# A change to a kernel

A Trainium2 kernel in raw Bass. Each change is traced through the code before it is run; then its result is given, and at the end why.

## The inputs

From the reference program:

~~~python
kernel_name = 'mk_conv_preact_d2_conv_nchw256_c097e9'
~~~

The reference program's inputs, by name, type and shape:

~~~text
x: float32 [4, 256, 64, 64]
L0_conv_cfc: float32 [256, 2]
L0_conv_theta_w: float32 [128, 256]
L0_conv_theta_b: float32 [128]
L0_conv_phi_w: float32 [128, 256]
L0_conv_phi_b: float32 [128]
L0_conv_g_w: float32 [128, 256]
L0_conv_g_b: float32 [128]
L0_conv_out_w: float32 [256, 128]
L0_conv_out_b: float32 [256]
L1_conv_w_qkv: float32 [768, 256]
L1_conv_w_out: float32 [256, 256]
L1_conv_b_out: float32 [256]
L1_conv_g: float32 [256]
~~~

## The kernel

This version passes the check below. Parts that the changes do not touch are left out, as marked.

~~~python
from contextlib import ExitStack
import concourse.bass as bass
from concourse import mybir
ALU = mybir.AluOpType
ACT = mybir.ActivationFunctionType
F32 = mybir.dt.float32
F32R = mybir.dt.float32r
AX = mybir.AxisListType
P = 128
N, C, L = 4, 256, 4096
KT = C // P
CH = C // 2
CK = 512
NCK = L // CK
QT = CK // P
NQ = 4
QW = L // NQ
JQ = QW // P
JT = L // P
GROUPS = 32
GC = C // GROUPS
EPS_GN = 1e-5
EPS_STD = 1e-5
EPS_LN = 1e-5
HEADS, DH = 8, 32
C_CFC0, C_CFC1, C_THB, C_PHB, C_GB, C_OUTB, C_BOUT, C_LNG = 0, 2, 4, 5, 6, 7, 9, 11
N_PAR = 13
def nonlocal_block(nc, x, par, wth, wph, wg, wout, x1):
    ctx = ExitStack()
    with ctx:
        def sb(name, shape, dt=F32):
            return ctx.enter_context(nc.sbuf_tensor(name, shape, dt))
        def sem(name):
            return ctx.enter_context(nc.semaphore(name))
# ... lines 35 to 57 left out
        tick = sb("tick", [P, 3])
        bst = sb("bst", [P, KT, NCK, 6])
        mv = sb("mv", [P, KT, 2])
# ... lines 61 to 68 left out
        psA = ctx.enter_context(nc.psum_tensor("psA", [P, 2, 2 * CK], F32))
        psT = ctx.enter_context(nc.psum_tensor("psT", [P, 3, CK], F32))
        psO = ctx.enter_context(nc.psum_tensor("psO", [P, CK], F32))
        w_loaded = sem("w_loaded")
        x_loaded = sem("x_loaded")
# ... lines 74 to 79 left out
        step = sem("step")
# ... lines 81 to 105 left out
        A_IMG = NCK + NCK * QT * NQ
        def a_idx(n, b, t, c):
            return n * A_IMG + NCK + b * (QT * NQ) + t * NQ + c
        T_STAGE = JT + 1 + KT + 1
        T_IMG = 2 + NCK * T_STAGE - 2
        T_INV, T_OUT, T_TH = JT, JT + 1, JT + 1 + KT
        assert T_STAGE % 3 == 0 and T_IMG % 3 == 0
        def t_base(n, b):
            late = 1 if isinstance(b, int) and b == NCK - 1 else 0
            return n * T_IMG + 2 + b * T_STAGE - late
        def t_slot(e, k):
            return (2 + k - e) % 3
        def cell(par, t, q):
            return probs[:, (t * NQ + q) if par == 0 else (q * NQ + t), :]
# ... lines 120 to 123 left out
        def _(sp):
            for dst, src in ((wth_s[:], wth.rearrange("(k p) o -> p k o", p=P)),
                             (wph_s[:], wph.rearrange("(k p) o -> p k o", p=P)),
                             (wg_s[:], wg.rearrange("(k p) o -> p k o", p=P)),
                             (wout_s[:], wout[:, :]), (pr[:], par[:, :])):
                sp.dma_start(dst, src).then_inc(w_loaded, 16)
            def stage(n, b, has_th):
                sp.wait_ge(res_free, 16 * (n * NCK + b + 1))
                sp.dma_start(res[:], x_v[n, :, :, bass.ds(b * CK, CK)]).then_inc(res_loaded, 16)
                if has_th:
                    sp.wait_ge(t_ready, n * T_IMG + b * T_STAGE + 2)
                    sp.dma_start(sq[:], x_v[n, :, :, bass.ds((b + 2) * CK, CK)]).then_inc(sq_loaded, 16)
                sp.wait_ge(t_used, t_base(n, b) + T_TH)
                sp.dma_start(x1_v[n, :, :, bass.ds(b * CK, CK)], res[:]).then_inc(res_free, 16)
            with sp.Fori(0, N) as n:
                for k in range(KT):
                    sp.dma_start(xs[:, k, :], x_v[n, :, k, :]).then_inc(x_loaded, 16)
                sp.dma_start(sq[:], x_v[n, :, :, 0:CK]).then_inc(sq_loaded, 16)
                sp.wait_ge(t_ready, n * T_IMG + 1)
                sp.dma_start(sq[:], x_v[n, :, :, CK:2 * CK]).then_inc(sq_loaded, 16)
                with sp.Fori(0, (NCK - 2) // 2) as pair:
                    for e in range(2):
                        stage(n, pair * 2 + e, True)
                stage(n, NCK - 2, False)
                stage(n, NCK - 1, False)
            sp.wait_ge(res_free, 16 * (N * NCK + 1))
        @block.gpsimd
        def _(pool):
            pool.memset(ident[:], 0.0).then_inc(const_step, 1)
            pool.memset(ones[:], 1.0).then_inc(consts, 1)
            pool.memset(tick[:], 0.0).then_inc(res_free, 16)
            pool.memset(grp[:], 1.0 / GC).then_inc(const_step, 1)
            pool.wait_ge(const_step, 2)
            pool.affine_select(out=ident[:], in_=ident[:], compare_op=ALU.not_equal, fill=1.0, base=0,
                               pattern=[[-1, P]], channel_multiplier=1).then_inc(consts, 1)
            gv = grp[:].rearrange("p (a c) -> p a c", c=GC)
            pool.affine_select(out=gv, in_=gv, compare_op=ALU.is_ge, fill=0.0, base=0,
                               pattern=[[-GC, P // GC], [0, GC]], channel_multiplier=1).then_inc(const_step, 1)
            pool.wait_ge(const_step, 3)
            pool.affine_select(out=gv, in_=gv, compare_op=ALU.is_ge, fill=0.0, base=GC - 1,
                               pattern=[[GC, P // GC], [0, GC]], channel_multiplier=-1).then_inc(consts, 1)
            def carry(i):
                pool.tensor_tensor(tick[:, i:i + 1], ab[:, 0, 0:1], ab[:, 0, 0:1], ALU.add)
            def s_block(n, b):
                pool.wait_ge(sq_loaded, 16 * (n * NCK + b + 1))
                carry(0)
                for k in range(KT):
                    ins = pool.tensor_scalar(sq[:, k, :], sq[:, k, :], ab[:, 0, k:k + 1], ab[:, 1, k:k + 1],
                                             ALU.mult, ALU.add)
                ins.then_inc(sq_ready, 1)
            def stage(n, b, has_th):
                pool.wait_ge(res_loaded, 16 * (n * NCK + b + 1))
                carry(2)
                for k in range(KT):
                    ins = pool.tensor_scalar(res[:, k, :], res[:, k, :], ab[:, 2, k:k + 1], ab[:, 1, k:k + 1],
                                             ALU.mult, ALU.add)
                ins.then_inc(res_ready, 1)
                if has_th:
                    s_block(n, b + 2)
            with pool.Fori(0, N) as n:
                pool.wait_ge(ab_ready, n + 1)
                s_block(n, 0)
                s_block(n, 1)
                with pool.Fori(0, (NCK - 2) // 2) as pair:
                    for e in range(2):
                        stage(n, pair * 2 + e, True)
                stage(n, NCK - 2, False)
                stage(n, NCK - 1, False)
# ... lines 192 to 195 left out
            def three_pass(out, lh, ll, rh, rl, start, stop):
                pe.matmul(out, lh, rh, start=start, stop=False)
                pe.matmul(out, ll, rh, start=False, stop=False)
                return pe.matmul(out, lh, rl, start=False, stop=stop)
            def theta(n, b, idx, slot):
                pe.wait_ge(sq_ready, n * NCK + b + 1)
                if idx is not None:
                    pe.wait_ge(t_used, idx - 2)
                for k in range(KT):
                    ins = pe.matmul(psT[:, slot, :], wth_s[:, k, :], sq[:, k, :], start=(k == 0), stop=(k == KT - 1))
                ins.then_inc(t_ready, 1)
            def scores(n, b, t, c):
                pe.wait_ge(a_used, a_idx(n, b, t, c) - 1)
                for h in range(2):
                    cols = slice(c * QW + h * CK, c * QW + (h + 1) * CK)
                    q = slice(t * P, (t + 1) * P)
                    ins = three_pass(psA[:, c % 2, h * CK:(h + 1) * CK], th_h[:, q], th_l[:, q],
                                     phi_h[:, cols], phi_l[:, cols], True, True)
                ins.then_inc(scored, 1)
            def turn(n, b, e, par, j):
                base = t_base(n, b)
                if j % JQ == 0:
                    pe.wait_ge(exped, (n * NCK + b + 1) * QT * NQ - NQ + j // JQ + 1)
                pe.wait_ge(t_used, base + max(j - 2, -1))
                for t in range(QT):
                    ins = pe.transpose(psT[:, t_slot(e, j), t * P:(t + 1) * P],
                                       cell(par, t, j // JQ)[:, (j % JQ) * P:(j % JQ + 1) * P], ident[:])
                ins.then_inc(t_ready, 1)
            def weigh(n, b, j):
                pe.wait_ge(t_used, t_base(n, b) + j + 1)
                s = j % 4
                ins = three_pass(psO[:, :], gT_h[:, j, :], gT_l[:, j, :], pT_h[:, s, :], pT_l[:, s, :],
                                 j == 0, j == JT - 1)
                if j == JT - 1:
                    ins.then_inc(pv_done, 1)
# ... lines 231 to 298 left out
            def exp(n, b, par, t, c):
                if c == 0:
                    act.wait_ge(negmax, (n * NCK + b) * QT + t + 1)
                act.activation(cell(par, t, c), cell(par, t, c), ACT.Exp, bias=nm[:, t:t + 1],
                               accum_out=den[:, par, t, c:c + 1]).then_inc(exped, 1)
            def theta_h(n, idx, slot):
                act.wait_ge(t_ready, idx + 1)
                act.activation(th_h[:], psT[:, slot, :], ACT.Identity,
                               bias=pr[:, C_THB:C_THB + 1]).then_inc(thh_ready, 1)
            def prob_h(n, b, e, j):
                act.wait_ge(t_ready, t_base(n, b) + j + 1)
                act.activation(pT_h[:, j % 4, :], psT[:, t_slot(e, j), :], ACT.Copy).then_inc(pTh_ready, 1)
# ... lines 311 to 367 left out
        def _(dve):
            def evac(n, b, par, t, c):
                dve.wait_ge(scored, (n * NCK + b) * QT * NQ + t * NQ + c + 1)
                dve.tensor_scalar(cell(par, t, c), psA[:, c % 2, :], 1.0, None, ALU.mult, ALU.max,
                                  accum_out=mx[:, t, c:c + 1]).then_inc(a_used, 1)
            def neg_max(n, b, t):
                dve.wait_ge(a_used, a_idx(n, b, t, NQ))
                dve.tensor_reduce(nm[:, t:t + 1], mx[:, t, :], AX.X, ALU.max, negate=True).then_inc(negmax, 1)
            def low(out, ps, bias, high):
                if bias is None:
                    return dve.tensor_tensor(out, ps, high.bitcast(F32), ALU.subtract)
                return dve.scalar_tensor_tensor(out=out, in0=ps, scalar=bias, in1=high.bitcast(F32),
                                                op0=ALU.add, op1=ALU.subtract)
            def theta_l(n, b, slot):
                dve.wait_ge(thh_ready, n * NCK + b + 1)
                low(th_l[:], psT[:, slot, :], pr[:, C_THB:C_THB + 1], th_h[:]).then_inc(t_used, 1)
            def prob_l(n, b, e, j):
                dve.wait_ge(pTh_ready, (n * NCK + b) * JT + j + 1)
                low(pT_l[:, j % 4, :], psT[:, t_slot(e, j), :], None, pT_h[:, j % 4, :]).then_inc(t_used, 1)
            def inverse_sums(n, b, par):
                dve.wait_ge(exped, (n * NCK + b + 1) * QT * NQ)
                dve.tensor_reduce(dsum[:, 0, :], den[:, par, :, :], AX.X, ALU.add).then_inc(sums, 1)
                dve.wait_ge(sums, (n * NCK + b) * 2 + 1)
                dve.reciprocal(dsum[:, 1, :], dsum[:, 0, :]).then_inc(sums, 1)
                dve.wait_ge(sums, (n * NCK + b) * 2 + 2)
                for t in range(QT):
                    ins = dve.tensor_scalar(dg[:, t, :], ident[:], dsum[:, 1, t:t + 1], None, ALU.mult)
                ins.then_inc(dg_ready, 1)
            def stage(n, b, e, par, has_a, has_th):
# ... lines 397 to 411 left out
                dve.wait_ge(rb_ready, n * NCK + b + 1)
                dve.tensor_tensor(o_n[:], psO[:], rb[:], ALU.mult).then_inc(t_used, 1)
                if has_a:
                    for c in range(1, NQ):
# ... lines 416 to 418 left out
                for k in range(KT):
                    dve.wait_ge(t_ready, t_base(n, b) + T_OUT + k + 1)
                    dve.scalar_tensor_tensor(out=res[:, k, :], in0=psT[:, t_slot(e, T_OUT + k), :],
                                             scalar=pr[:, C_OUTB + k:C_OUTB + k + 1], in1=res[:, k, :],
                                             op0=ALU.add, op1=ALU.add).then_inc(t_used, 1)
                if has_th:
                    theta_l(n, b + 2, t_slot(e, T_TH))
            dve.wait_ge(consts, 3)
            dve.wait_ge(w_loaded, 80)
            with dve.Fori(0, N) as n:
                count = [0]
                def link(ins, wait=True):
                    count[0] += 1
                    ins.then_inc(step, 1)
                    if wait:
                        dve.wait_ge(step, n * STEPS + count[0])
                tt, ts_ = dve.tensor_tensor, dve.tensor_scalar
                dve.wait_ge(x_loaded, 32 * (n + 1))
                for k in range(KT):
                    for c in range(NCK):
# ... lines 439 to 476 left out
                def s_chunk(c):
                    cols = slice(c * CK, (c + 1) * CK)
                    ts_(xs[:, 1, cols], xs[:, 1, cols], ab[:, 0, 1:2], ab[:, 1, 1:2],
                        ALU.mult, ALU.add).then_inc(s1_ready, 1)
                s_chunk(0)
                s_chunk(1)
# ... lines 483 to 506 left out
def linear_attention_block(nc, x1, par, wqkv, wout, y):
    ctx = ExitStack()
    with ctx:
        def sb(name, shape, dt=F32):
            return ctx.enter_context(nc.sbuf_tensor("l1_" + name, shape, dt))
        def sem(name):
            return ctx.enter_context(nc.semaphore("l1_" + name))
        xb = sb("xb", [P, 2, KT, L])
# ... lines 515 to 531 left out
        ident = sb("ident", [P, P])
        omean = sb("omean", [P, P])
        grp = sb("grp", [P, P])
        tick = sb("tick", [P, 1])
        bst = sb("bst", [P, KT, NCK, 6])
        mv = sb("mv", [P, KT, 2])
        me = sb("me", [P, 2, KT])
# ... lines 539 to 541 left out
        epsc = sb("epsc", [P, 1])
# ... lines 543 to 547 left out
        room = vT[:].rearrange("p j c -> p (j c)")
        sqr = room[:, 0:4 * CK].rearrange("p (a o c) -> p a o c", a=2, o=KT)
        zb = room[:, 4 * CK:8 * CK].rearrange("p (a o c) -> p a o c", a=2, o=KT)
        ssq = room[:, 8 * CK:10 * CK].rearrange("p (a c) -> p a c", a=2)
        std = room[:, 10 * CK:12 * CK].rearrange("p (a c) -> p a c", a=2)
        rstd = room[:, 12 * CK:13 * CK]
        ps = ctx.enter_context(nc.psum_tensor("l1_ps", [P, 8, CK], F32))
        w_loaded = sem("w_loaded")
        x_loaded = [sem("x_loaded0"), sem("x_loaded1")]
        y_stored = sem("y_stored")
# ... lines 558 to 560 left out
        wl_ready = sem("wl_ready")
        b_mean = sem("b_mean")
        bc_ready = sem("bc_ready")
        step = sem("step")
        root = sem("root")
        gp_done = sem("gp_done")
        t_normed = sem("t_normed")
# ... lines 568 to 586 left out
        m_step = sem("m_step")
        m_mm = sem("m_mm")
        y_mm = sem("y_mm")
        sq_ready = sem("sq_ready")
        ss_ready = sem("ss_ready")
        var_mm = sem("var_mm")
        std_ready = sem("std_ready")
        rstd_ready = sem("rstd_ready")
        z_ready = sem("z_ready")
        y_ready = sem("y_ready")
        NP = NCK * 2
        NS = NCK * KT
        x1_v = x1.rearrange("n (k p) l -> n p k l", p=P)
        y_v = y.rearrange("n (k p) l -> n p k l", p=P)
        def chunk(c):
            return bass.ds(c * CK, CK)
        block = ctx.enter_context(nc.Block())
        @block.sync
        def _(sp):
            for dst, src in ((wf, wqkv.rearrange("(k p) o -> p k o", p=P)),
                             (wo[:], wout.rearrange("(k p) o -> p k o", p=P)), (pr[:], par[:, :])):
                sp.dma_start(dst, src).then_inc(w_loaded, 16)
            for n in range(2):
                for k in range(KT):
                    sp.dma_start(xb[:, n, k, :], x1_v[n, :, k, :]).then_inc(x_loaded[n], 16)
            for n in range(2, N):
                sp.wait_ge(y_stored, 16 * NCK * (n - 1))
                for k in range(KT):
                    sp.dma_start(xb[:, n % 2, k, :], x1_v[n, :, k, :]).then_inc(x_loaded[n % 2], 16)
            sp.wait_ge(y_stored, 16 * NCK * N)
        @block.gpsimd
        def _(pool):
            pool.memset(ident[:], 0.0).then_inc(const_step, 1)
            pool.memset(grp[:], 1.0 / GC).then_inc(const_step, 1)
            pool.memset(omean[:], 1.0 / C).then_inc(consts, 1)
            pool.memset(epsc[:], EPS_LN).then_inc(consts, 1)
            pool.memset(cm[:], 0.0).then_inc(consts, 1)
            pool.wait_ge(const_step, 2)
            pool.affine_select(out=ident[:], in_=ident[:], compare_op=ALU.not_equal, fill=1.0, base=0,
                               pattern=[[-1, P]], channel_multiplier=1).then_inc(consts, 1)
            gv = grp[:].rearrange("p (a c) -> p a c", c=GC)
            pool.affine_select(out=gv, in_=gv, compare_op=ALU.is_ge, fill=0.0, base=0,
                               pattern=[[-GC, P // GC], [0, GC]], channel_multiplier=1).then_inc(const_step, 1)
            pool.wait_ge(const_step, 3)
            pool.affine_select(out=gv, in_=gv, compare_op=ALU.is_ge, fill=0.0, base=GC - 1,
                               pattern=[[GC, P // GC], [0, GC]], channel_multiplier=-1).then_inc(consts, 1)
            def t_low(n, c, buf):
                pool.wait_ge(th_ready, n * NCK + c + 1)
                pool.tensor_tensor(t_l[:, buf, :, :], tf[:], t_h[:, buf, :, :].bitcast(F32),
                                   ALU.subtract).then_inc(tl_ready, 1)
            def q_norm(n, c, h):
                pool.wait_ge(q_inv, n * NP + c * 2 + h + 1)
                v = qs[:, h, :, :].rearrange("p t (a d) -> p (t a) d", d=DH)
                pool.tensor_tensor(v, v, rq[:, h, 2, :].unsqueeze(2).to_broadcast([P, 2 * HEADS, DH]),
                                   ALU.mult).then_inc(q_normed, 1)
            def chunk_qkv(n, c, buf, more):
                q_norm(n, c, 0)
                if more:
                    t_low(n, c + 1, 1 - buf)
                q_norm(n, c, 1)
            with pool.Fori(0, N) as n:
                t_low(n, 0, 0)
                with pool.Fori(0, NCK // 2 - 1) as pair:
                    for e in range(2):
                        chunk_qkv(n, pair * 2 + e, e, True)
                chunk_qkv(n, NCK - 2, 0, True)
                chunk_qkv(n, NCK - 1, 1, False)
                with pool.Fori(0, NCK // 2) as pair:
                    for e in range(2):
                        pool.wait_ge(sq_ready, n * NCK + pair * 2 + e + 1)
                        pool.tensor_tensor(ssq[:, e, :], sqr[:, e, 0, :], sqr[:, e, 1, :],
                                           ALU.add).then_inc(ss_ready, 1)
        @block.tensor
        def _(pe):
# ... lines 661 to 666 left out
            pe.wait_ge(wh_ready, KT)
            pe.wait_ge(wl_ready, KT)
            def qv(n, c, buf, h, first):
                if not first:
                    pe.wait_ge(v_copied, n * NP + c * 2 + h - 1)
                for t in range(2):
                    at = slice((2 * h + t) * P, (2 * h + t + 1) * P)
                    for k in range(KT):
                        for i, (a, b) in enumerate(((t_h, wh), (t_l, wh), (t_h, wl))):
                            ins = pe.matmul(ps[:, 2 * h + t, :], a[:, buf, k, at], b[:, k, 0:2 * C],
                                            start=(k == 0 and i == 0), stop=(k == KT - 1 and i == 2))
                ins.then_inc(qv_mm, 1)
            def k_proj(n, c, buf, o, first):
                if not first:
                    pe.wait_ge(k_copied, n * NS + c * KT + o - 1)
                w = slice((4 + o) * P, (5 + o) * P)
                for k in range(KT):
                    for i, (a, b) in enumerate(((wh, t_h), (wl, t_h), (wh, t_l))):
                        ins = pe.matmul(ps[:, 4 + o, :], a[:, k, w], b[:, buf, k, :],
                                        start=(k == 0 and i == 0), stop=(k == KT - 1 and i == 2))
                ins.then_inc(k_mm, 1)
            def q_turn(n, c, h, first):
                pe.wait_ge(q_normed, n * NP + c * 2 + h + 1)
                if not first:
                    pe.wait_ge(q_copied, n * NP + c * 2 + h - 1)
                for o in range(KT):
                    for t in range(2):
                        ins = pe.transpose(ps[:, 6 + h, (2 * o + t) * P:(2 * o + t + 1) * P],
                                           qs[:, h, t, o * P:(o + 1) * P], ident[:])
                ins.then_inc(q_turned, 1)
            def chunk_qkv(n, c, buf, first, second=False):
                pe.wait_ge(tl_ready, n * NCK + c + 1)
                pe.wait_ge(th_ready, n * NCK + c + 1)
                qv(n, c, buf, 0, first)
                if not first:
                    q_turn(n, c - 1, 1, second)
                k_proj(n, c, buf, 0, first)
                qv(n, c, buf, 1, first)
                q_turn(n, c, 0, first)
                k_proj(n, c, buf, 1, first)
            def k_turn(n, c, o, first):
                pe.wait_ge(k_exped, n * NS + c * KT + o + 1)
                if not first:
                    pe.wait_ge(kT_ready, n * NS + c * KT + o - 1)
                for t in range(QT):
                    ins = pe.transpose(ps[:, 4 + o, t * P:(t + 1) * P], ke[:, o, t * P:(t + 1) * P], ident[:])
                ins.then_inc(k_turned, 1)
            def context(n, c, o, start, stop):
                pe.wait_ge(kT_ready, n * NS + c * KT + o + 1)
                for t in range(QT):
                    ins = pe.matmul(ps[:, 6 + o, 0:P], kT[:, o, t * P:(t + 1) * P],
                                    vT[:, c * QT + t, o * P:(o + 1) * P],
                                    start=(start and t == 0), stop=(stop and t == QT - 1),
                                    skip_group_check=True)
                ins.then_inc(ctx_mm, 1)
            def y_prod(n, c, par, first):
                if not first:
                    pe.wait_ge(z_ready, n * NCK + c - 1)
                for o in range(KT):
                    for g in range(KT):
                        ins = pe.matmul(ps[:, 2 * par + o, :], mTc[:, g, o * P:(o + 1) * P], q[:, g, chunk(c)],
                                        start=(g == 0), stop=(g == KT - 1))
                ins.then_inc(y_mm, 1)
            def var(n, c, par):
                pe.wait_ge(ss_ready, n * NCK + c + 1)
                pe.matmul(ps[:, 4 + par, :], omean[:], ssq[:, par, :], start=True, stop=True).then_inc(var_mm, 1)
            with pe.Fori(0, N) as n:
                pe.wait_ge(step, n * G_STEPS + 4)
                pe.matmul(ps[:, 6, 0:2 * KT], grp[:], me[:].rearrange("p a k -> p (a k)"),
                          start=True, stop=True).then_inc(gp_done, 1)
                chunk_qkv(n, 0, 0, True)
                chunk_qkv(n, 1, 1, False, True)
                with pe.Fori(1, NCK // 2) as pair:
                    for e in range(2):
# ... lines 741 to 753 left out
                for o in range(KT):
                    context(n, NCK - 1, o, False, True)
                pe.wait_ge(m_step, n * M_STEPS + 3)
                for g in range(KT):
                    ins = pe.transpose(ps[:, 0, g * P:(g + 1) * P], cm[:, g, :], ident[:])
                ins.then_inc(m_mm, 1)
                pe.wait_ge(m_step, n * M_STEPS + 4)
                for g in range(KT):
                    ins = pe.matmul(ps[:, 1, g * C:(g + 1) * C], cT[:, g, :], wo[:, g, :], start=True, stop=True)
                ins.then_inc(m_mm, 1)
                pe.wait_ge(m_step, (n + 1) * M_STEPS)
                y_prod(n, 0, 0, True)
                y_prod(n, 1, 1, True)
                var(n, 0, 0)
# ... lines 768 to 773 left out
        def _(act):
# ... lines 775 to 779 left out
            act.wait_ge(consts, 5)
            def t_high(n, c, buf):
                act.wait_ge(t_normed, n * NCK + c + 1)
                act.activation(t_h[:, buf, :, :], tf[:], ACT.Copy).then_inc(th_ready, 1)
            def q_exp(n, c, h):
                act.wait_ge(q_shifted, n * NP + c * 2 + h + 1)
                act.activation(qs[:, h, :, :], qs[:, h, :, :], ACT.Exp).then_inc(q_exped, 1)
            def v_copy(n, c, h):
                act.activation(vT[:, bass.ds(c * QT + 2 * h, 2), :], ps[:, 2 * h:2 * h + 2, C:2 * C],
                               ACT.Copy).then_inc(v_copied, 1)
            def q_copy(n, c, h):
                act.wait_ge(q_turned, n * NP + c * 2 + h + 1)
                act.activation(q[:, :, bass.ds(c * CK + h * 2 * P, 2 * P)],
                               ps[:, 6 + h, :].rearrange("p (o t) -> p o t", o=KT), ACT.Copy).then_inc(q_copied, 1)
            def chunk_qkv(n, c, buf, first, more):
                q_exp(n, c, 0)
                v_copy(n, c, 0)
                if more:
                    t_high(n, c + 1, 1 - buf)
                if not first:
                    q_copy(n, c - 1, 1)
                q_exp(n, c, 1)
                v_copy(n, c, 1)
                q_copy(n, c, 0)
            def k_exp(n, c, o, first):
                if not first:
                    act.wait_ge(k_turned, n * NS + c * KT + o - 1)
                act.activation(ke[:, o, :], kraw[:, o, chunk(c)], ACT.Exp, bias=kcol[:, 0, o:o + 1],
                               accum_out=kst[:, o, 1, bass.ds(c, 1)]).then_inc(k_exped, 1)
            def square(n, c, par):
                act.wait_ge(y_mm, n * NCK + c + 1)
                for o in range(KT):
                    ins = act.activation(sqr[:, par, o, :], ps[:, 2 * par + o, :], ACT.Square, bias=bc[:, o:o + 1])
                ins.then_inc(sq_ready, 1)
            def deviation(n, c, par):
                act.wait_ge(var_mm, n * NCK + c + 1)
                act.activation(std[:, par, :], ps[:, 4 + par, :], ACT.Sqrt, bias=epsc[:, 0:1]).then_inc(std_ready, 1)
            def store(n, c):
                act.wait_ge(y_ready, n * NCK + c + 1)
                act.dma_start(y_v[n, :, :, chunk(c)], xb[:, n % 2, :, chunk(c)]).then_inc(y_stored, 16)
            act.wait_ge(bc_ready, 2)
            with act.Fori(0, N) as n:
                act.wait_ge(step, n * G_STEPS + G_ROOT)
                act.activation(sm[:, 4, :], sm[:, 3, :], ACT.Sqrt).then_inc(root, 1)
                t_high(n, 0, 0)
                chunk_qkv(n, 0, 0, True, True)
                chunk_qkv(n, 1, 1, False, True)
                with act.Fori(1, NCK // 2 - 1) as pair:
                    for e in range(2):
# ... lines 829 to 835 left out
                with act.Fori(1, NCK) as c:
                    for o in range(KT):
                        k_exp(n, c, o, False)
                square(n, 0, 0)
                square(n, 1, 1)
                deviation(n, 0, 0)
                with act.Fori(1, NCK // 2) as pair:
                    for e in range(2):
                        square(n, pair * 2 + e, e)
                        deviation(n, pair * 2 + e - 1, 1 - e)
                        store(n, pair * 2 + e - 2)
                deviation(n, NCK - 1, 1)
                store(n, NCK - 2)
                store(n, NCK - 1)
                act.wait_ge(y_stored, 16 * NCK * (n + 1))
        @block.vector
        def _(dve):
            dve.wait_ge(w_loaded, 48)
            dve.wait_ge(consts, 5)
            dve.wait_ge(b_mean, 1)
            dve.tensor_copy(msum[:, 0, 0:1], ps[:, 0, 0:1]).then_inc(bc_ready, 1)
            dve.wait_ge(bc_ready, 1)
            dve.tensor_scalar(bc[:], pr[:, C_BOUT:C_BOUT + KT], msum[:, 0, 0:1], None,
# ... lines 859 to 865 left out
            def heads(ap):
                return ap.rearrange("p t (a d) -> p t a d", d=DH)
            def t_norm(n, c, half, first=False):
                if not first:
                    dve.wait_ge(tl_ready, n * NCK + c)
                for k in range(KT):
                    ins = dve.tensor_scalar(tf[:, k, :], xb[:, half, k, chunk(c)], ab[:, 0, k:k + 1],
                                            ab[:, 1, k:k + 1], ALU.mult, ALU.add)
                ins.then_inc(t_normed, 1)
            def q_shift(n, c, h):
                i = n * NP + c * 2 + h
                dve.wait_ge(qv_mm, i + 1)
                src = heads(ps[:, 2 * h:2 * h + 2, 0:C])
                dve.tensor_reduce(rq[:, h, 0, :], src, AX.X, ALU.max).then_inc(q_maxed, 1)
                dve.wait_ge(q_maxed, i + 1)
                dve.tensor_tensor(heads(qs[:, h, :, :]), src,
                                  rq[:, h, 0, :].rearrange("p (t a) -> p t a", t=2).unsqueeze(3)
                                  .to_broadcast([P, 2, HEADS, DH]), ALU.subtract).then_inc(q_shifted, 1)
            def q_sum(n, c, h):
                i = n * NP + c * 2 + h
                dve.wait_ge(q_exped, i + 1)
                dve.tensor_reduce(rq[:, h, 1, :], heads(qs[:, h, :, :]), AX.X, ALU.add).then_inc(q_summed, 1)
                dve.wait_ge(q_summed, i + 1)
                dve.reciprocal(rq[:, h, 2, :], rq[:, h, 1, :]).then_inc(q_inv, 1)
            def k_copy(n, c, o):
                dve.wait_ge(k_mm, n * NS + c * KT + o + 1)
                dve.tensor_scalar(kraw[:, o, chunk(c)], ps[:, 4 + o, :], 1.0, None, ALU.mult, ALU.max,
                                  accum_out=kst[:, o, 0, bass.ds(c, 1)]).then_inc(k_copied, 1)
            def kT_copy(n, c, o, first):
                if not first:
                    dve.wait_ge(ctx_mm, n * NS + c * KT + o - 1)
                dve.wait_ge(k_turned, n * NS + c * KT + o + 1)
                dve.tensor_copy(kT[:, o, :], ps[:, 4 + o, :]).then_inc(kT_ready, 1)
            def z_and_y(n, c, par, half):
                dve.wait_ge(std_ready, n * NCK + c + 1)
                dve.reciprocal(rstd, std[:, par, :]).then_inc(rstd_ready, 1)
                dve.wait_ge(rstd_ready, n * NCK + c + 1)
                for o in range(KT):
                    ins = dve.scalar_tensor_tensor(out=zb[:, par, o, :], in0=ps[:, 2 * par + o, :], scalar=bc[:, o:o + 1],
                                                   in1=rstd, op0=ALU.add, op1=ALU.mult)
                ins.then_inc(z_ready, 1)
                dve.wait_ge(z_ready, n * NCK + c + 1)
                for o in range(KT):
                    at = xb[:, half, o, chunk(c)]
                    ins = dve.scalar_tensor_tensor(out=at, in0=zb[:, par, o, :], scalar=pr[:, C_LNG + o:C_LNG + o + 1],
                                                   in1=at, op0=ALU.mult, op1=ALU.add)
                ins.then_inc(y_ready, 1)
            with dve.Fori(0, N // 2) as two:
              for half in range(2):
                n = two * 2 + half
                count = [0]
                def link(ins):
                    count[0] += 1
                    ins.then_inc(step, 1)
                    dve.wait_ge(step, n * G_STEPS + count[0])
                tt = dve.tensor_tensor
                dve.wait_ge(x_loaded[half], two * 32 + 32)
                for k in range(KT):
                    for c in range(NCK):
                        ins = dve.bn_stats(bst[:, k, c, :], xb[:, half, k, c * CK:(c + 1) * CK])
                link(ins)
                dve.memset(tick[:], 0.0)
                for k in range(KT):
                    ins = dve.bn_aggr(mv[:, k, :], bst[:, k, :, :])
                link(ins)
                mean, var = mv[:, :, 0], mv[:, :, 1]
                dve.tensor_copy(me[:, 0, :], mean)
                link(tt(sm[:, 0, :], mean, mean, ALU.mult))
                link(tt(me[:, 1, :], sm[:, 0, :], var, ALU.add))
                dve.wait_ge(gp_done, n + 1)
                link(dve.tensor_copy(gs[:].rearrange("p a k -> p (a k)"), ps[:, 6, 0:2 * KT]))
                link(tt(sm[:, 1, :], gs[:, 0, :], gs[:, 0, :], ALU.mult))
                link(tt(sm[:, 2, :], gs[:, 1, :], sm[:, 1, :], ALU.subtract))
                link(dve.tensor_scalar(sm[:, 3, :], sm[:, 2, :], EPS_GN, None, ALU.add))
                assert count[0] == G_ROOT
                dve.wait_ge(root, n + 1)
                link(dve.reciprocal(ab[:, 0, :], sm[:, 4, :]))
                link(dve.scalar_tensor_tensor(out=ab[:, 1, :], in0=gs[:, 0, :], scalar=-1.0, in1=ab[:, 0, :],
                                              op0=ALU.mult, op1=ALU.mult))
                assert count[0] == G_STEPS
                t_norm(n, 0, half, True)
                def chunk_qk(c):
                    q_shift(n, c, 0)
                    k_copy(n, c, 0)
                    q_sum(n, c, 0)
                    q_shift(n, c, 1)
                    k_copy(n, c, 1)
                    q_sum(n, c, 1)
# ... lines 954 to 956 left out
                chunk_qk(NCK - 1)
                dve.wait_ge(k_copied, (n + 1) * NS)
                dve.tensor_reduce(kcol[:, 0, :], kst[:, :, 0, :], AX.X, ALU.max, negate=True).then_inc(k_negmax, 1)
                for o in range(KT):
                    kT_copy(n, 0, o, True)
                with dve.Fori(1, NCK) as c:
                    for o in range(KT):
                        kT_copy(n, c, o, False)
                m = [n * M_STEPS]
                def mlink(ins):
                    m[0] = m[0] + 1
                    ins.then_inc(m_step, 1)
                    dve.wait_ge(m_step, m[0])
                dve.wait_ge(k_exped, (n + 1) * NS)
                mlink(dve.tensor_reduce(kcol[:, 1, :], kst[:, :, 1, :], AX.X, ALU.add))
                mlink(dve.reciprocal(kcol[:, 2, :], kcol[:, 1, :]))
# ... lines 973 to 987 left out
                for g in range(KT):
                    ins = dve.tensor_scalar(mTc[:, g, :], mT[:, g, :], msum[:, 1, g:g + 1], None, ALU.add)
                ins.then_inc(m_step, 1)
                with dve.Fori(0, NCK // 2) as pair:
                    for e in range(2):
                        z_and_y(n, pair * 2 + e, e, half)
G_ROOT, G_STEPS, M_STEPS = 8, 10, 8
def program(nc, x, par, wth, wph, wg, wout, wqkv, wo, y):
    x1 = nc.dram_tensor("x1_between", [N, C, L], F32, kind="Internal").ap()
    nonlocal_block(nc, x, par, wth, wph, wg, wout, x1)
    linear_attention_block(nc, x1, par, wqkv, wo, y)
def kernel(**inputs):
# ... lines 1000 to 1002 left out
    def columns(a):
        return np.asarray(a).reshape(-1, P).T
    i = {name: np.asarray(a) for name, a in inputs.items()}
    par = np.concatenate([columns(a) for a in (
        i["L0_conv_cfc"][:, 0], i["L0_conv_cfc"][:, 1], i["L0_conv_theta_b"], i["L0_conv_phi_b"], i["L0_conv_g_b"],
        i["L0_conv_out_b"], i["L1_conv_b_out"], i["L1_conv_g"])], axis=1)
# ... lines 1009 to 1013 left out
    for name, a in arrays.items():
        fed[f"in_{name}"] = np.ascontiguousarray(a)
        args.append(nc.dram_tensor(f"in_{name}", a.shape, mybir.dt.from_np(a.dtype), kind="ExternalInput").ap())
    args.append(nc.dram_tensor("out_y", [N, C, L], F32, kind="ExternalOutput").ap())
# ... lines 1018 to 1021 left out
~~~

## The check

Each version is built for the chip and then run in the instruction-level simulator with its race detector on. The run must end, and the outputs must be finite and agree with the reference within bounds. A version can fail by a data race, a semaphore race, a deadlock, NaN or inf, wrong values, a read of memory that it has not written, or a refusal by the build. The simulator fills memory that was never written with NaN and refuses most reads of bytes that still belong to an earlier tile.

## Change 1, to the kernel above

~~~diff
--- before.py
+++ after.py
@@ -532,7 +532,7 @@
         ident = sb("ident", [P, P])
         omean = sb("omean", [P, P])
         grp = sb("grp", [P, P])
-        tick = sb("tick", [P, 1])
+        tick = sb("tick", [P, 4])
         bst = sb("bst", [P, KT, NCK, 6])
         mv = sb("mv", [P, KT, 2])
         me = sb("me", [P, 2, KT])
@@ -549,8 +549,8 @@
         sqr = room[:, 0:4 * CK].rearrange("p (a o c) -> p a o c", a=2, o=KT)
         zb = room[:, 4 * CK:8 * CK].rearrange("p (a o c) -> p a o c", a=2, o=KT)
         ssq = room[:, 8 * CK:10 * CK].rearrange("p (a c) -> p a c", a=2)
-        std = room[:, 10 * CK:12 * CK].rearrange("p (a c) -> p a c", a=2)
-        rstd = room[:, 12 * CK:13 * CK]
+        logv = room[:, 10 * CK:12 * CK].rearrange("p (a c) -> p a c", a=2)
+        rstd = room[:, 12 * CK:14 * CK].rearrange("p (a c) -> p a c", a=2)
         ps = ctx.enter_context(nc.psum_tensor("l1_ps", [P, 8, CK], F32))
         w_loaded = sem("w_loaded")
         x_loaded = [sem("x_loaded0"), sem("x_loaded1")]
@@ -561,6 +561,7 @@
         wl_ready = sem("wl_ready")
         b_mean = sem("b_mean")
         bc_ready = sem("bc_ready")
+        stats = sem("stats")
         step = sem("step")
         root = sem("root")
         gp_done = sem("gp_done")
@@ -590,7 +591,7 @@
         sq_ready = sem("sq_ready")
         ss_ready = sem("ss_ready")
         var_mm = sem("var_mm")
-        std_ready = sem("std_ready")
+        log_ready = sem("log_ready")
         rstd_ready = sem("rstd_ready")
         z_ready = sem("z_ready")
         y_ready = sem("y_ready")
@@ -610,10 +611,11 @@
                 for k in range(KT):
                     sp.dma_start(xb[:, n, k, :], x1_v[n, :, k, :]).then_inc(x_loaded[n], 16)
             for n in range(2, N):
-                sp.wait_ge(y_stored, 16 * NCK * (n - 1))
+                sp.wait_ge(y_stored, 16 * (NCK * (n - 1) + 1))
                 for k in range(KT):
                     sp.dma_start(xb[:, n % 2, k, :], x1_v[n, :, k, :]).then_inc(x_loaded[n % 2], 16)
-            sp.wait_ge(y_stored, 16 * NCK * N)
+            sp.sem_inc(x_loaded[N % 2], 16 * KT)
+            sp.wait_ge(y_stored, 16 * (NCK * N + 1))
         @block.gpsimd
         def _(pool):
             pool.memset(ident[:], 0.0).then_inc(const_step, 1)
@@ -621,6 +623,8 @@
             pool.memset(omean[:], 1.0 / C).then_inc(consts, 1)
             pool.memset(epsc[:], EPS_LN).then_inc(consts, 1)
             pool.memset(cm[:], 0.0).then_inc(consts, 1)
+            for i, (s, count) in enumerate(((y_stored, 16), (z_ready, 2), (log_ready, 2))):
+                pool.memset(tick[:, i + 1:i + 2], 0.0).then_inc(s, count)
             pool.wait_ge(const_step, 2)
             pool.affine_select(out=ident[:], in_=ident[:], compare_op=ALU.not_equal, fill=1.0, base=0,
                                pattern=[[-1, P]], channel_multiplier=1).then_inc(consts, 1)
@@ -644,13 +648,14 @@
                 if more:
                     t_low(n, c + 1, 1 - buf)
                 q_norm(n, c, 1)
+            t_low(0, 0, 0)
             with pool.Fori(0, N) as n:
-                t_low(n, 0, 0)
                 with pool.Fori(0, NCK // 2 - 1) as pair:
                     for e in range(2):
                         chunk_qkv(n, pair * 2 + e, e, True)
                 chunk_qkv(n, NCK - 2, 0, True)
                 chunk_qkv(n, NCK - 1, 1, False)
+                t_low(n + 1, 0, 0)
                 with pool.Fori(0, NCK // 2) as pair:
                     for e in range(2):
                         pool.wait_ge(sq_ready, n * NCK + pair * 2 + e + 1)
@@ -667,7 +672,9 @@
             pe.wait_ge(wh_ready, KT)
             pe.wait_ge(wl_ready, KT)
             def qv(n, c, buf, h, first):
-                if not first:
+                if first:
+                    pe.wait_ge(z_ready, n * NCK + 1 + h)
+                else:
                     pe.wait_ge(v_copied, n * NP + c * 2 + h - 1)
                 for t in range(2):
                     at = slice((2 * h + t) * P, (2 * h + t + 1) * P)
@@ -677,7 +684,9 @@
                                             start=(k == 0 and i == 0), stop=(k == KT - 1 and i == 2))
                 ins.then_inc(qv_mm, 1)
             def k_proj(n, c, buf, o, first):
-                if not first:
+                if first:
+                    pe.wait_ge(log_ready, n * NCK + 1 + o)
+                else:
                     pe.wait_ge(k_copied, n * NS + c * KT + o - 1)
                 w = slice((4 + o) * P, (5 + o) * P)
                 for k in range(KT):
@@ -698,12 +707,12 @@
                 pe.wait_ge(tl_ready, n * NCK + c + 1)
                 pe.wait_ge(th_ready, n * NCK + c + 1)
                 qv(n, c, buf, 0, first)
+                k_proj(n, c, buf, 0, first)
                 if not first:
                     q_turn(n, c - 1, 1, second)
-                k_proj(n, c, buf, 0, first)
                 qv(n, c, buf, 1, first)
+                k_proj(n, c, buf, 1, first)
                 q_turn(n, c, 0, first)
-                k_proj(n, c, buf, 1, first)
             def k_turn(n, c, o, first):
                 pe.wait_ge(k_exped, n * NS + c * KT + o + 1)
                 if not first:
@@ -721,7 +730,7 @@
                 ins.then_inc(ctx_mm, 1)
             def y_prod(n, c, par, first):
                 if not first:
-                    pe.wait_ge(z_ready, n * NCK + c - 1)
+                    pe.wait_ge(z_ready, n * NCK + c + 1)
                 for o in range(KT):
                     for g in range(KT):
                         ins = pe.matmul(ps[:, 2 * par + o, :], mTc[:, g, o * P:(o + 1) * P], q[:, g, chunk(c)],
@@ -730,10 +739,12 @@
             def var(n, c, par):
                 pe.wait_ge(ss_ready, n * NCK + c + 1)
                 pe.matmul(ps[:, 4 + par, :], omean[:], ssq[:, par, :], start=True, stop=True).then_inc(var_mm, 1)
-            with pe.Fori(0, N) as n:
-                pe.wait_ge(step, n * G_STEPS + 4)
+            def group_means(n):
+                pe.wait_ge(step, n * G_STEPS + 3)
                 pe.matmul(ps[:, 6, 0:2 * KT], grp[:], me[:].rearrange("p a k -> p (a k)"),
                           start=True, stop=True).then_inc(gp_done, 1)
+            group_means(0)
+            with pe.Fori(0, N) as n:
                 chunk_qkv(n, 0, 0, True)
                 chunk_qkv(n, 1, 1, False, True)
                 with pe.Fori(1, NCK // 2) as pair:
@@ -761,6 +772,7 @@
                 for g in range(KT):
                     ins = pe.matmul(ps[:, 1, g * C:(g + 1) * C], cT[:, g, :], wo[:, g, :], start=True, stop=True)
                 ins.then_inc(m_mm, 1)
+                group_means(n + 1)
                 pe.wait_ge(m_step, (n + 1) * M_STEPS)
                 y_prod(n, 0, 0, True)
                 y_prod(n, 1, 1, True)
@@ -811,17 +823,21 @@
                 for o in range(KT):
                     ins = act.activation(sqr[:, par, o, :], ps[:, 2 * par + o, :], ACT.Square, bias=bc[:, o:o + 1])
                 ins.then_inc(sq_ready, 1)
-            def deviation(n, c, par):
+            def inverse_deviation(n, c, par):
                 act.wait_ge(var_mm, n * NCK + c + 1)
-                act.activation(std[:, par, :], ps[:, 4 + par, :], ACT.Sqrt, bias=epsc[:, 0:1]).then_inc(std_ready, 1)
+                act.activation(logv[:, par, :], ps[:, 4 + par, :], ACT.Ln, bias=epsc[:, 0:1]).then_inc(log_ready, 1)
+                act.wait_ge(log_ready, n * NCK + c + 3)
+                act.activation(rstd[:, par, :], logv[:, par, :], ACT.Exp, scale=-0.5).then_inc(rstd_ready, 1)
             def store(n, c):
                 act.wait_ge(y_ready, n * NCK + c + 1)
                 act.dma_start(y_v[n, :, :, chunk(c)], xb[:, n % 2, :, chunk(c)]).then_inc(y_stored, 16)
             act.wait_ge(bc_ready, 2)
-            with act.Fori(0, N) as n:
+            def next_image(n):
                 act.wait_ge(step, n * G_STEPS + G_ROOT)
                 act.activation(sm[:, 4, :], sm[:, 3, :], ACT.Sqrt).then_inc(root, 1)
                 t_high(n, 0, 0)
+            next_image(0)
+            with act.Fori(0, N) as n:
                 chunk_qkv(n, 0, 0, True, True)
                 chunk_qkv(n, 1, 1, False, True)
                 with act.Fori(1, NCK // 2 - 1) as pair:
@@ -836,18 +852,19 @@
                 with act.Fori(1, NCK) as c:
                     for o in range(KT):
                         k_exp(n, c, o, False)
+                next_image(n + 1)
+                act.wait_ge(y_stored, 16 * (n * NCK + 1))
                 square(n, 0, 0)
                 square(n, 1, 1)
-                deviation(n, 0, 0)
+                inverse_deviation(n, 0, 0)
                 with act.Fori(1, NCK // 2) as pair:
                     for e in range(2):
                         square(n, pair * 2 + e, e)
-                        deviation(n, pair * 2 + e - 1, 1 - e)
+                        inverse_deviation(n, pair * 2 + e - 1, 1 - e)
                         store(n, pair * 2 + e - 2)
-                deviation(n, NCK - 1, 1)
+                inverse_deviation(n, NCK - 1, 1)
                 store(n, NCK - 2)
                 store(n, NCK - 1)
-                act.wait_ge(y_stored, 16 * NCK * (n + 1))
         @block.vector
         def _(dve):
             dve.wait_ge(w_loaded, 48)
@@ -897,53 +914,63 @@
                 dve.wait_ge(k_turned, n * NS + c * KT + o + 1)
                 dve.tensor_copy(kT[:, o, :], ps[:, 4 + o, :]).then_inc(kT_ready, 1)
             def z_and_y(n, c, par, half):
-                dve.wait_ge(std_ready, n * NCK + c + 1)
-                dve.reciprocal(rstd, std[:, par, :]).then_inc(rstd_ready, 1)
                 dve.wait_ge(rstd_ready, n * NCK + c + 1)
                 for o in range(KT):
                     ins = dve.scalar_tensor_tensor(out=zb[:, par, o, :], in0=ps[:, 2 * par + o, :], scalar=bc[:, o:o + 1],
-                                                   in1=rstd, op0=ALU.add, op1=ALU.mult)
+                                                   in1=rstd[:, par, :], op0=ALU.add, op1=ALU.mult)
                 ins.then_inc(z_ready, 1)
-                dve.wait_ge(z_ready, n * NCK + c + 1)
+                dve.wait_ge(z_ready, n * NCK + c + 3)
                 for o in range(KT):
                     at = xb[:, half, o, chunk(c)]
                     ins = dve.scalar_tensor_tensor(out=at, in0=zb[:, par, o, :], scalar=pr[:, C_LNG + o:C_LNG + o + 1],
                                                    in1=at, op0=ALU.mult, op1=ALU.add)
                 ins.then_inc(y_ready, 1)
-            with dve.Fori(0, N // 2) as two:
-              for half in range(2):
-                n = two * 2 + half
-                count = [0]
-                def link(ins):
-                    count[0] += 1
-                    ins.then_inc(step, 1)
-                    dve.wait_ge(step, n * G_STEPS + count[0])
-                tt = dve.tensor_tensor
-                dve.wait_ge(x_loaded[half], two * 32 + 32)
-                for k in range(KT):
-                    for c in range(NCK):
-                        ins = dve.bn_stats(bst[:, k, c, :], xb[:, half, k, c * CK:(c + 1) * CK])
-                link(ins)
-                dve.memset(tick[:], 0.0)
+            tt = dve.tensor_tensor
+            mean, var = mv[:, :, 0], mv[:, :, 1]
+            class Steps:
+                def __init__(self, sem, first, done=0):
+                    self.sem, self.first, self.done = sem, first, done
+                def __call__(self, ins):
+                    self.done += 1
+                    ins.then_inc(self.sem, 1)
+                    dve.wait_ge(self.sem, self.first + self.done)
+            def channel_means(n):
+                link = Steps(step, n * G_STEPS)
+                dve.wait_ge(stats, (n + 1) * NCK)
+                dve.memset(tick[:, 0:1], 0.0)
                 for k in range(KT):
                     ins = dve.bn_aggr(mv[:, k, :], bst[:, k, :, :])
                 link(ins)
-                mean, var = mv[:, :, 0], mv[:, :, 1]
                 dve.tensor_copy(me[:, 0, :], mean)
                 link(tt(sm[:, 0, :], mean, mean, ALU.mult))
                 link(tt(me[:, 1, :], sm[:, 0, :], var, ALU.add))
+            def norm_columns(n):
+                link = Steps(step, n * G_STEPS, 3)
                 dve.wait_ge(gp_done, n + 1)
                 link(dve.tensor_copy(gs[:].rearrange("p a k -> p (a k)"), ps[:, 6, 0:2 * KT]))
                 link(tt(sm[:, 1, :], gs[:, 0, :], gs[:, 0, :], ALU.mult))
                 link(tt(sm[:, 2, :], gs[:, 1, :], sm[:, 1, :], ALU.subtract))
                 link(dve.tensor_scalar(sm[:, 3, :], sm[:, 2, :], EPS_GN, None, ALU.add))
-                assert count[0] == G_ROOT
+                assert link.done == G_ROOT
                 dve.wait_ge(root, n + 1)
                 link(dve.reciprocal(ab[:, 0, :], sm[:, 4, :]))
                 link(dve.scalar_tensor_tensor(out=ab[:, 1, :], in0=gs[:, 0, :], scalar=-1.0, in1=ab[:, 0, :],
                                               op0=ALU.mult, op1=ALU.mult))
-                assert count[0] == G_STEPS
-                t_norm(n, 0, half, True)
+                assert link.done == G_STEPS
+            def chunk_stats(c, buf):
+                for k in range(KT):
+                    ins = dve.bn_stats(bst[:, k, bass.ds(c, 1), :].rearrange("p a s -> p (a s)"),
+                                       xb[:, buf, k, chunk(c)])
+                ins.then_inc(stats, 1)
+            dve.wait_ge(x_loaded[0], 16 * KT)
+            for c in range(NCK):
+                chunk_stats(c, 0)
+            channel_means(0)
+            norm_columns(0)
+            t_norm(0, 0, 0, True)
+            with dve.Fori(0, N // 2) as two:
+              for half in range(2):
+                n = two * 2 + half
                 def chunk_qk(c):
                     q_shift(n, c, 0)
                     k_copy(n, c, 0)
@@ -957,16 +984,16 @@
                 chunk_qk(NCK - 1)
                 dve.wait_ge(k_copied, (n + 1) * NS)
                 dve.tensor_reduce(kcol[:, 0, :], kst[:, :, 0, :], AX.X, ALU.max, negate=True).then_inc(k_negmax, 1)
+                dve.wait_ge(x_loaded[1 - half], two * 16 * KT + 16 * KT * (1 + half))
                 for o in range(KT):
                     kT_copy(n, 0, o, True)
+                chunk_stats(0, 1 - half)
                 with dve.Fori(1, NCK) as c:
                     for o in range(KT):
                         kT_copy(n, c, o, False)
-                m = [n * M_STEPS]
-                def mlink(ins):
-                    m[0] = m[0] + 1
-                    ins.then_inc(m_step, 1)
-                    dve.wait_ge(m_step, m[0])
+                    chunk_stats(c, 1 - half)
+                channel_means(n + 1)
+                mlink = Steps(m_step, n * M_STEPS)
                 dve.wait_ge(k_exped, (n + 1) * NS)
                 mlink(dve.tensor_reduce(kcol[:, 1, :], kst[:, :, 1, :], AX.X, ALU.add))
                 mlink(dve.reciprocal(kcol[:, 2, :], kcol[:, 1, :]))
@@ -988,10 +1015,12 @@
                 for g in range(KT):
                     ins = dve.tensor_scalar(mTc[:, g, :], mT[:, g, :], msum[:, 1, g:g + 1], None, ALU.add)
                 ins.then_inc(m_step, 1)
+                norm_columns(n + 1)
+                t_norm(n + 1, 0, 1 - half, True)
                 with dve.Fori(0, NCK // 2) as pair:
                     for e in range(2):
                         z_and_y(n, pair * 2 + e, e, half)
-G_ROOT, G_STEPS, M_STEPS = 8, 10, 8
+G_ROOT, G_STEPS, M_STEPS = 7, 9, 8
 def program(nc, x, par, wth, wph, wg, wout, wqkv, wo, y):
     x1 = nc.dram_tensor("x1_between", [N, C, L], F32, kind="Internal").ap()
     nonlocal_block(nc, x, par, wth, wph, wg, wout, x1)
~~~

### Trace

1. Hunks in order.
- `tick` goes from 1 to 4 columns (12 more bytes per partition).
- `std` becomes `logv` (room 10 to 12 CK). `rstd` becomes two buffers (12 to 14 CK).
- Semaphore `stats` is new, and `std_ready` becomes `log_ready`.
- SP: `y_stored` thresholds gain 16, and `sem_inc(x_loaded[N % 2], 32)` is added.
- Pool: three memsets seed `y_stored` 16, `z_ready` 2, `log_ready` 2. `t_low(n + 1, 0, 0)` moves before the ssq loop.
- PE: first-trip waits on `z_ready` and `log_ready`; `k_proj` goes ahead of `q_turn`; `y_prod` threshold +2; `group_means(n + 1)` moves into the tail of image n.
- ACT: Ln then Exp replaces Sqrt; `next_image(n + 1)` moves before `square`; the closing `y_stored` wait moves before `square`.
- DVE: statistics, `channel_means`, `norm_columns`, `t_norm` for image n+1 move into image n; G_ROOT, G_STEPS are 7, 9.

2. Space: `vT` is viewed as `p (j c)` with 32 x 256 = 8192 = 16 CK elements, judging by `v_copy` and `context` indices, so 14 CK fits. `sqr` 0-4, `zb` 4-8, `ssq` 8-10, `logv` 10-12 and `rstd` 12-14 are disjoint. `Exp` and `Ln` with SBUF outputs are ordinary activations; the new bias and scale forms fit out = func(scale*in + bias).

3. `y_stored`. Seed 16, then 8 stores of 16 per image. ACT waits `16 * (n * NCK + 1)` before `square(n, 0)`: 16, 144, 272, 400. Can stores of a later image fill SP's 144 for n=2? Stores of image 1 follow ACT's wait for 144, so only the seed and all eight stores of image 0 can make it. The same holds for 272. Several DMAs share the semaphore, yet every wait asks for the full total, so partial increments cannot meet it. SP's last wait is 528 = 16*33, reachable.

4. `x_loaded`. DVE waits on `x_loaded[1 - half]`: n=0 [1]>=32; n=1 [0]>=64; n=2 [1]>=64; n=3 [0]>=96. Loads give [0]=64 and [1]=64, and the `sem_inc` gives [0]=96. Could `sem_inc` satisfy n=1's 64 early? SP first waits for 272, hence image 1's stores, which need `z_and_y(1, ...)`, which DVE issues after its wait for 64. The increment is ordered. At n=3 the phantom image reads `xb[0]`, holding finite results of image 2; the stores also only read it.

5. Does moving loads forward overwrite data? Image 2 enters `xb[0]` after 144, when image 0 is stored. DVE's `chunk_stats(c, 0)` comes after the 64 wait. At n=3 DVE rereads its own earlier writes; `y_ready`, then ACT's `q_exped` waited on in `q_sum`, orders them.

6. `stats` and `step`. Eight initial chunks give 8, meeting `(0 + 1) * NCK`; image n adds 8, so n+1 asks 16 to 40, the last exactly reached. `channel_means` makes steps 1-3 (aggregate, square, second moment); PE waits for +3, after `me[:, 1, :]`. `norm_columns` makes 4-7, G_ROOT 7, then 8-9. Both asserts hold. For n=3 the steps run 36+9=45 and ACT asks 36+7.

7. `z_ready` with its seed of 2. After z(n, c) the count is 8n+c+3, which DVE waits for. `y_prod(c)` asks 8n+c+1, that is z(c-2), which used the same `ps[:, 2 * par + o]`. `qv` first: image 1 asks 9 (z(0,6), banks 0-1) and 10 (z(0,7), banks 2-3): the right pairs. Image 0 asks 1 and 2, met only by Pool's memset. DVE's first z follows PE work behind that wait, so the seed cannot be confused with its increments.

8. `log_ready`. Ln(n, c) brings 8n+c+3, and ACT waits for exactly that before Exp, which covers the same-engine read. `k_proj` first asks 8n+1+o: for image 1, Ln(0,6) on bank 4 and Ln(0,7) on bank 5, the last readers of those banks.

9. Rings in the tail. Does Exp(c+2) overwrite `rstd[:, par, :]` still read by z(c)? Exp(c+2) follows `var_mm`, `ss_ready`, `sq_ready`, `y_mm` of c+2, and `y_prod(c+2)` waits z(c). That chain also covers `sqr`, `ssq` and bank 4+par.

10. With ACT's end wait removed, `v_copy(n + 1)` writes `vT`, which overlays the tail buffers. `store(n, NCK - 1)` waits for the last `y_ready`, so all z, `zb` and `rstd` reads are over; Pool's `sqr` read and PE's `ssq` read lie behind the same chain. `q_copy(n + 1)` overwrites `q` only after every `y_prod`.

11. Bank 6. `group_means(n + 1)` comes after the PE wait `m_step` +4, past the +3 wait that precedes transposing `cm`. The lines filling `cm` are left out (973-987). DVE reads it after `gp_done`; the next bank-6 writer, `q_turn(n + 1, 0, 0)`, follows `tl_ready`, which follows `t_norm` and `norm_columns`.

12. `t_norm(n + 1, 0, ..., True)` takes no wait of its own. Old readers of `tf` include `t_high` and `t_low` of chunk 7; for these, PE waited `tl_ready` for chunk 7 before `k_mm`, and DVE's `k_copied` wait stands after that. `t_h[:, 0]` and `t_l[:, 0]` last served chunk 6, finished by then.

13. PE reorder. `q_shift(c+1, 0)` rewrites `qs[:, 0]` after `qv_mm` of (c+1, 0); PE issues `q_turn(c, 0)` before it, and the Trainium skill's TensorE page says matmuls complete in program order. `qs[:, 1]` likewise: `q_turn(c-1, 1)` still precedes `qv(c, 1)`. `k_proj(c, 0)` needs `k_copied(c-1, 0)`, which DVE performs without needing the delayed `q_turn`. No cycle.

14. Cross-engine cycle in the tail: DVE `norm_columns(n+1)` needs PE's `group_means`, which needs `step` +3, issued before the m steps. `root` needs ACT's `next_image`, which precedes `square`. Pool's `t_low(n+1)` needs `th_ready` from there and then serves `sq_ready`. PE's `var(n, 0)` waits only after all that. The phantom image has a partner for each wait, so the last trip ends.

15. Forecast: no fault follows from the printed lines. Unseen are the middle of the m phase and parts of the PE and ACT loops. The riskiest new access is `v_copy(n + 1)` into `vT` over the tail buffers, closed by `act.wait_ge(y_ready, n * NCK + c + 1)` in `store`. The version should pass.

Verdict before the run: it passes the check (chance of passing: 88 in 100).

### Result

The version passed the check.

## Why change 1 passed

A near version failed with a data race:

~~~text
PsumBankConflict: PSUM bank conflict (core 0): PE WRITE(l1_ps) and the earlier Activation READ(l1_ps) both use PSUM bank 4, partitions 0-31, and nothing orders them: the earlier instruction is Activation instruction #1855 and engine PE is only synchronized with Activation instructions through #1854.
Prior Instruction I-5707 : ACT Activation wait:S[l1_var_mm]>=R[Activation_tmp_5656] out=[dt.float32@l1_vT_set+5120:[[8192, 128], [1, 512]]] in=[dt.float32@l1_ps_set+2048:[[4096, 128], [1, 512]], dt.float32@l1_epsc_set:[[1, 128], [1, 1]], 1, 0] func=ActivationFunctionType.Ln  update:S[l1_log_ready]++1
[cut]
~~~

From that version to this one (the hunks that bear on the fault; one other is left out):

~~~diff
--- before.py
+++ after.py
@@ -624,5 +624,6 @@
             pool.memset(epsc[:], EPS_LN).then_inc(consts, 1)
             pool.memset(cm[:], 0.0).then_inc(consts, 1)
-            pool.memset(tick[:, 1:2], 0.0).then_inc(y_stored, 16)
+            for i, (s, count) in enumerate(((y_stored, 16), (z_ready, 2), (log_ready, 2))):
+                pool.memset(tick[:, i + 1:i + 2], 0.0).then_inc(s, count)
             pool.wait_ge(const_step, 2)
             pool.affine_select(out=ident[:], in_=ident[:], compare_op=ALU.not_equal, fill=1.0, base=0,
@@ -672,5 +673,7 @@
             pe.wait_ge(wl_ready, KT)
             def qv(n, c, buf, h, first):
-                if not first:
+                if first:
+                    pe.wait_ge(z_ready, n * NCK + 1 + h)
+                else:
                     pe.wait_ge(v_copied, n * NP + c * 2 + h - 1)
                 for t in range(2):
@@ -682,5 +685,7 @@
                 ins.then_inc(qv_mm, 1)
             def k_proj(n, c, buf, o, first):
-                if not first:
+                if first:
+                    pe.wait_ge(log_ready, n * NCK + 1 + o)
+                else:
                     pe.wait_ge(k_copied, n * NS + c * KT + o - 1)
                 w = slice((4 + o) * P, (5 + o) * P)
@@ -726,5 +731,5 @@
             def y_prod(n, c, par, first):
                 if not first:
-                    pe.wait_ge(z_ready, n * NCK + c - 1)
+                    pe.wait_ge(z_ready, n * NCK + c + 1)
                 for o in range(KT):
                     for g in range(KT):
@@ -822,5 +827,5 @@
                 act.wait_ge(var_mm, n * NCK + c + 1)
                 act.activation(logv[:, par, :], ps[:, 4 + par, :], ACT.Ln, bias=epsc[:, 0:1]).then_inc(log_ready, 1)
-                act.wait_ge(log_ready, n * NCK + c + 1)
+                act.wait_ge(log_ready, n * NCK + c + 3)
                 act.activation(rstd[:, par, :], logv[:, par, :], ACT.Exp, scale=-0.5).then_inc(rstd_ready, 1)
             def store(n, c):
@@ -915,5 +920,5 @@
                                                    in1=rstd[:, par, :], op0=ALU.add, op1=ALU.mult)
                 ins.then_inc(z_ready, 1)
-                dve.wait_ge(z_ready, n * NCK + c + 1)
+                dve.wait_ge(z_ready, n * NCK + c + 3)
                 for o in range(KT):
                     at = xb[:, half, o, chunk(c)]
~~~

The weak place is PSUM banks 4 and 5 at the image boundary. In the starting kernel ACT issued `t_high(n, 0, 0)` only after the previous image's `act.wait_ge(y_stored, 16 * NCK * (n + 1))`, and PE's first chunk waits on `th_ready`, so that chunk came after every read of the old tail.

The change moves `next_image(n + 1)` ahead of `square` and puts off that closing wait until just before the next image's `square`. `th_ready` and `tl_ready` then say nothing about the tail's later `Ln` reads.

The near version shows the gap. I-5707 is `Ln` reading `l1_ps_set+2048`, which is 4 x 512, so bank 4, and no order ties it to a PE write. The printed part of the message does not name the PE instruction. By elimination among the printed writers of bank 4 it is the next image's `k_proj` with `first`, which there had no wait of its own; `k_turn` comes after it on PE. `var` two chunks later is ordered through `sq_ready` and `ss_ready`.

Here `pe.wait_ge(log_ready, n * NCK + 1 + o)` closes it. With the seed of 2, Ln(0, 6) brings the count to 9 and Ln(0, 7) to 10, which is what image 1 asks for banks 4 and 5. Likewise `z_ready` 9 and 10 guard banks 0-1 and 2-3.

The rule is the message's bank-conflict check; the Trainium skill's PSUM page makes access to one bank and quadrant by two engines at the same time a hardware error. On the chip: not run.

The trace in hindsight. The forecast was right. Step 8 decided it: it matched image 1's counts of 9 and 10 to Ln(0, 6) and Ln(0, 7), the reads that the near version left unordered; step 7 did the same for `z_ready`. Step 15 named `v_copy` into `vT` as the riskiest access, while the near run broke at bank 4. Step 11 rested in part on the left-out lines that fill `cm`, and step 14 on loops printed only in part; the pass settles both for the simulator.

To carry over. When work for the next image is moved ahead of the current image's tail and a closing wait is removed, find for each PSUM bank the tail's last reader and check that the next image's first writer is ordered after that very read, directly or through a chain, with any semaphore seed counted in.
